# Filler matmuls on the tensor engine in the neighbourhood-attention loop, to keep its clock up

A Trainium2 kernel in raw Bass, reviewed for correctness before it was run.

## The reference

~~~python
import numpy as np
import jax
import jax.numpy as jnp
def _softmax(x, axis=-1):
    return jax.nn.softmax(x, axis=axis)
def _gelu(x):
    return jax.nn.gelu(x, approximate=True)
def _silu(x):
    return jax.nn.silu(x)
def _sigmoid(x):
    return jax.nn.sigmoid(x)
def _layernorm(x, axis=-1, eps=1e-05):
    m = jnp.mean(x, axis=axis, keepdims=True)
    v = jnp.var(x, axis=axis, keepdims=True)
    return (x - m) / jnp.sqrt(v + eps)
def _scatter_add(tgt, idx, src, axis=0):
    return tgt.at[idx].add(src)
def _segment_sum(src, seg, n):
    return jax.ops.segment_sum(src, seg, n)
kernel_name = 'mk_conv_attn_hybrid_d2_conv_nhwc128_r2_5cfb89'
def setup_inputs(seed: int=0):
    np.random.seed(seed)
    _w = jnp.asarray
    def _rec_inputs():
        import jax
        import jax.numpy as jnp
        _gk = jax.random.key(seed)
        x = -0.000929 + 1 * jax.random.normal(jax.random.fold_in(_gk, 1), (2, 32, 32, 64), jnp.float32)
        return x
    x = _rec_inputs()
    def _L0_conv_setup():
        import jax, jax.numpy as jnp
        import numpy as np
        NUM_HEADS = 4
        KERNEL = 7
        def _layernorm(x, g, b, eps=1e-05):
            m = x.mean(-1, keepdims=True)
            v = ((x - m) ** 2).mean(-1, keepdims=True)
            return (x - m) * jax.lax.rsqrt(v + eps) * g + b
        def _window_idx(L, k):
            start = np.clip(np.arange(L) - k // 2, 0, L - k)
            idx = start[:, None] + np.arange(k)[None, :]
            rel = idx - np.arange(L)[:, None] + (k - 1)
            return (jnp.asarray(idx), jnp.asarray(rel))
        def _neighborhood_attention(x, qkv_w, qkv_b, rpb, proj_w, proj_b):
            B, H, W, C = x.shape
            nh, k = (NUM_HEADS, KERNEL)
            hd = C // nh
            qkv = (x @ qkv_w + qkv_b).reshape(B, H, W, 3, nh, hd)
            qkv = jnp.transpose(qkv, (3, 0, 4, 1, 2, 5))
            q = qkv[0] * hd ** (-0.5)
            key = qkv[1]
            val = qkv[2]
            idx_i, rel_i = _window_idx(H, k)
            idx_j, rel_j = _window_idx(W, k)
            kwin = key[:, :, idx_i][:, :, :, :, idx_j]
            vwin = val[:, :, idx_i][:, :, :, :, idx_j]
            attn = jnp.einsum('nhijc,nhiajbc->nhijab', q, kwin)
            bias = rpb[:, rel_i][..., rel_j]
            bias = jnp.transpose(bias, (0, 1, 3, 2, 4))
            attn = attn + bias[None]
            attn = jax.nn.softmax(attn.reshape(B, nh, H, W, k * k), axis=-1)
            attn = attn.reshape(B, nh, H, W, k, k)
            out = jnp.einsum('nhijab,nhiajbc->nhijc', attn, vwin)
            out = jnp.transpose(out, (0, 2, 3, 1, 4)).reshape(B, H, W, C)
            return out @ proj_w + proj_b
        B, H, W, C = (2, 32, 32, 64)
        hidden = int(C * 4.0)
        k2 = 2 * KERNEL - 1
        key = jax.random.key(seed)
        ks = jax.random.split(key, 8)
        s = 0.02
        return {'x': jax.random.normal(ks[0], (B, H, W, C), jnp.float32), 'norm1_g': jnp.ones((C,), jnp.float32), 'norm1_b': jnp.zeros((C,), jnp.float32), 'qkv_w': jax.random.normal(ks[1], (C, 3 * C), jnp.float32) * s, 'qkv_b': jnp.zeros((3 * C,), jnp.float32), 'rpb': jax.random.normal(ks[2], (NUM_HEADS, k2, k2), jnp.float32) * s, 'proj_w': jax.random.normal(ks[3], (C, C), jnp.float32) * s, 'proj_b': jnp.zeros((C,), jnp.float32), 'norm2_g': jnp.ones((C,), jnp.float32), 'norm2_b': jnp.zeros((C,), jnp.float32), 'fc1_w': jax.random.normal(ks[4], (C, hidden), jnp.float32) * s, 'fc1_b': jnp.zeros((hidden,), jnp.float32), 'fc2_w': jax.random.normal(ks[5], (hidden, C), jnp.float32) * s, 'fc2_b': jnp.zeros((C,), jnp.float32)}
    _L0_conv_all = _L0_conv_setup()
    _L0_conv_in = {k: v for k, v in _L0_conv_all.items() if k in ('norm1_g', 'norm1_b', 'qkv_w', 'qkv_b', 'rpb', 'proj_w', 'proj_b', 'norm2_g', 'norm2_b', 'fc1_w', 'fc1_b', 'fc2_w', 'fc2_b')}
    del _L0_conv_all
    def _L1_attn_setup():
        import jax, jax.numpy as jnp
        import numpy as np
        EMB = 64
        HEADS = 8
        B, T = (4, 1024)
        key = jax.random.key(seed)
        ks = jax.random.split(key, 6)
        s_in = 1.0 / np.sqrt(EMB)
        s_un = 1.0 / np.sqrt(EMB * HEADS)
        return {'x': jax.random.normal(ks[0], (B, T, EMB), dtype=jnp.float32), 'Wq': jax.random.normal(ks[1], (EMB, EMB * HEADS), dtype=jnp.float32) * s_in, 'Wk': jax.random.normal(ks[2], (EMB, EMB * HEADS), dtype=jnp.float32) * s_in, 'Wv': jax.random.normal(ks[3], (EMB, EMB * HEADS), dtype=jnp.float32) * s_in, 'Wu': jax.random.normal(ks[4], (EMB * HEADS, EMB), dtype=jnp.float32) * s_un, 'bu': jnp.zeros((EMB,), dtype=jnp.float32)}
    _L1_attn_all = _L1_attn_setup()
    _L1_attn_in = {k: v for k, v in _L1_attn_all.items() if k in ('Wq', 'Wk', 'Wv', 'Wu', 'bu')}
    del _L1_attn_all
    def _L1_ffn_setup():
        import jax, jax.numpy as jnp
        import numpy as np
        NB, NOPS = (33, 19)
        D, H = (64, 256)
        B, S = (8, 512)
        CARRY_OPS = [0, 1, 2, 10, 11, 12, 13]
        def _build_masks():
            am = np.zeros((NB, NOPS), dtype=bool)
            fm = np.zeros((NB, NOPS), dtype=bool)
            fm[0, :] = True
            for b in range(1, 8):
                am[b, CARRY_OPS] = True
                fm[b, CARRY_OPS] = True
            am[8, [14, 15, 8, 9]] = True
            fm[8, [14, 15, 8, 9]] = True
            for b in range(16, 32):
                fm[b, [3, 4]] = True
            am[32, [10, 11, 12, 13]] = True
            fm[32, [5, 6, 7, 2, 4, 10, 11, 12, 13]] = True
            return (jnp.asarray(am), jnp.asarray(fm))
        key = jax.random.key(seed)
        ks = jax.random.split(key, 9)
        sd = 1.0 / np.sqrt(D)
        sh = 1.0 / np.sqrt(H)
        am, fm = _build_masks()
        return {'x': jax.random.normal(ks[0], (B, S, D), jnp.float32), 'ffn_w1': jax.random.normal(ks[1], (NB, NOPS, D, H), jnp.float32) * sd, 'ffn_b1': jnp.zeros((NB, NOPS, H), jnp.float32), 'ffn_w2': jax.random.normal(ks[2], (NB, NOPS, H, D), jnp.float32) * sh, 'ffn_b2': jnp.zeros((NB, NOPS, D), jnp.float32), 'wq': jax.random.normal(ks[3], (NB, NOPS, D, D), jnp.float32) * sd, 'wk': jax.random.normal(ks[4], (NB, NOPS, D, D), jnp.float32) * sd, 'wv': jax.random.normal(ks[5], (NB, NOPS, D, D), jnp.float32) * sd, 'wo': jax.random.normal(ks[6], (NB, NOPS, D, D), jnp.float32) * sd, 'attn_mask': am, 'ffn_mask': fm}
    _L1_ffn_all = _L1_ffn_setup()
    _L1_ffn_in = {k: v for k, v in _L1_ffn_all.items() if k in ('ffn_w1', 'ffn_b1', 'ffn_w2', 'ffn_b2', 'wq', 'wk', 'wv', 'wo', 'attn_mask', 'ffn_mask')}
    del _L1_ffn_all
    return {'x': x, 'L0_conv_norm1_g': _L0_conv_in['norm1_g'], 'L0_conv_norm1_b': _L0_conv_in['norm1_b'], 'L0_conv_qkv_w': _L0_conv_in['qkv_w'], 'L0_conv_qkv_b': _L0_conv_in['qkv_b'], 'L0_conv_rpb': _L0_conv_in['rpb'], 'L0_conv_proj_w': _L0_conv_in['proj_w'], 'L0_conv_proj_b': _L0_conv_in['proj_b'], 'L0_conv_norm2_g': _L0_conv_in['norm2_g'], 'L0_conv_norm2_b': _L0_conv_in['norm2_b'], 'L0_conv_fc1_w': _L0_conv_in['fc1_w'], 'L0_conv_fc1_b': _L0_conv_in['fc1_b'], 'L0_conv_fc2_w': _L0_conv_in['fc2_w'], 'L0_conv_fc2_b': _L0_conv_in['fc2_b'], 'L1_attn_Wq': _L1_attn_in['Wq'], 'L1_attn_Wk': _L1_attn_in['Wk'], 'L1_attn_Wv': _L1_attn_in['Wv'], 'L1_attn_Wu': _L1_attn_in['Wu'], 'L1_attn_bu': _L1_attn_in['bu'], 'L1_ffn_ffn_w1': _L1_ffn_in['ffn_w1'], 'L1_ffn_ffn_b1': _L1_ffn_in['ffn_b1'], 'L1_ffn_ffn_w2': _L1_ffn_in['ffn_w2'], 'L1_ffn_ffn_b2': _L1_ffn_in['ffn_b2'], 'L1_ffn_wq': _L1_ffn_in['wq'], 'L1_ffn_wk': _L1_ffn_in['wk'], 'L1_ffn_wv': _L1_ffn_in['wv'], 'L1_ffn_wo': _L1_ffn_in['wo'], 'L1_ffn_attn_mask': _L1_ffn_in['attn_mask'], 'L1_ffn_ffn_mask': _L1_ffn_in['ffn_mask']}
def reference(x, L0_conv_norm1_g, L0_conv_norm1_b, L0_conv_qkv_w, L0_conv_qkv_b, L0_conv_rpb, L0_conv_proj_w, L0_conv_proj_b, L0_conv_norm2_g, L0_conv_norm2_b, L0_conv_fc1_w, L0_conv_fc1_b, L0_conv_fc2_w, L0_conv_fc2_b, L1_attn_Wq, L1_attn_Wk, L1_attn_Wv, L1_attn_Wu, L1_attn_bu, L1_ffn_ffn_w1, L1_ffn_ffn_b1, L1_ffn_ffn_w2, L1_ffn_ffn_b2, L1_ffn_wq, L1_ffn_wk, L1_ffn_wv, L1_ffn_wo, L1_ffn_attn_mask, L1_ffn_ffn_mask):
    import jax
    import jax.numpy as jnp
    def _L0_conv_ref(x, norm1_g, norm1_b, qkv_w, qkv_b, rpb, proj_w, proj_b, norm2_g, norm2_b, fc1_w, fc1_b, fc2_w, fc2_b):
        import jax, jax.numpy as jnp
        import numpy as np
        NUM_HEADS = 4
        KERNEL = 7
        def _layernorm(x, g, b, eps=1e-05):
            m = x.mean(-1, keepdims=True)
            v = ((x - m) ** 2).mean(-1, keepdims=True)
            return (x - m) * jax.lax.rsqrt(v + eps) * g + b
        def _window_idx(L, k):
            start = np.clip(np.arange(L) - k // 2, 0, L - k)
            idx = start[:, None] + np.arange(k)[None, :]
            rel = idx - np.arange(L)[:, None] + (k - 1)
            return (jnp.asarray(idx), jnp.asarray(rel))
        def _neighborhood_attention(x, qkv_w, qkv_b, rpb, proj_w, proj_b):
            B, H, W, C = x.shape
            nh, k = (NUM_HEADS, KERNEL)
            hd = C // nh
            qkv = (x @ qkv_w + qkv_b).reshape(B, H, W, 3, nh, hd)
            qkv = jnp.transpose(qkv, (3, 0, 4, 1, 2, 5))
            q = qkv[0] * hd ** (-0.5)
            key = qkv[1]
            val = qkv[2]
            idx_i, rel_i = _window_idx(H, k)
            idx_j, rel_j = _window_idx(W, k)
            kwin = key[:, :, idx_i][:, :, :, :, idx_j]
            vwin = val[:, :, idx_i][:, :, :, :, idx_j]
            attn = jnp.einsum('nhijc,nhiajbc->nhijab', q, kwin)
            bias = rpb[:, rel_i][..., rel_j]
            bias = jnp.transpose(bias, (0, 1, 3, 2, 4))
            attn = attn + bias[None]
            attn = jax.nn.softmax(attn.reshape(B, nh, H, W, k * k), axis=-1)
            attn = attn.reshape(B, nh, H, W, k, k)
            out = jnp.einsum('nhijab,nhiajbc->nhijc', attn, vwin)
            out = jnp.transpose(out, (0, 2, 3, 1, 4)).reshape(B, H, W, C)
            return out @ proj_w + proj_b
        h = _neighborhood_attention(_layernorm(x, norm1_g, norm1_b), qkv_w, qkv_b, rpb, proj_w, proj_b)
        x = x + h
        y = _layernorm(x, norm2_g, norm2_b)
        y = jax.nn.gelu(y @ fc1_w + fc1_b, approximate=False)
        y = y @ fc2_w + fc2_b
        return x + y
    def _L1_attn_ref(x, Wq, Wk, Wv, Wu, bu):
        import jax, jax.numpy as jnp
        import numpy as np
        EMB = 64
        HEADS = 8
        B, T = (4, 1024)
        b, t, e = x.shape
        h = HEADS
        scale = e ** (-0.25)
        q = (x @ Wq).reshape(b, t, h, e) * scale
        k = (x @ Wk).reshape(b, t, h, e) * scale
        v = (x @ Wv).reshape(b, t, h, e)
        dot = jnp.einsum('bqhe,bkhe->bhqk', q, k)
        att = jax.nn.softmax(dot, axis=-1)
        out = jnp.einsum('bhqk,bkhe->bqhe', att, v).reshape(b, t, h * e)
        return out @ Wu + bu
    def _L1_ffn_ref(x, ffn_w1, ffn_b1, ffn_w2, ffn_b2, wq, wk, wv, wo, attn_mask, ffn_mask):
        import jax, jax.numpy as jnp
        import numpy as np
        NB, NOPS = (33, 19)
        D, H = (64, 256)
        B, S = (8, 512)
        CARRY_OPS = [0, 1, 2, 10, 11, 12, 13]
        def _build_masks():
            am = np.zeros((NB, NOPS), dtype=bool)
            fm = np.zeros((NB, NOPS), dtype=bool)
            fm[0, :] = True
            for b in range(1, 8):
                am[b, CARRY_OPS] = True
                fm[b, CARRY_OPS] = True
            am[8, [14, 15, 8, 9]] = True
            fm[8, [14, 15, 8, 9]] = True
            for b in range(16, 32):
                fm[b, [3, 4]] = True
            am[32, [10, 11, 12, 13]] = True
            fm[32, [5, 6, 7, 2, 4, 10, 11, 12, 13]] = True
            return (jnp.asarray(am), jnp.asarray(fm))
        scale = jnp.asarray(1.0 / np.sqrt(D), x.dtype)
        def step(h, p):
            op = jnp.argmax(h[0, 0, :NOPS])
            q = h @ p['wq'][op]
            k = h @ p['wk'][op]
            v = h @ p['wv'][op]
            attn = jax.nn.softmax(jnp.einsum('bqd,bkd->bqk', q, k) * scale, axis=-1)
            y = jnp.einsum('bqk,bkd->bqd', attn, v) @ p['wo'][op]
            h = jnp.where(p['am'][op], y, h)
            z = jax.nn.relu(h @ p['w1'][op] + p['b1'][op]) @ p['w2'][op] + p['b2'][op]
            h = jnp.where(p['fm'][op], z, h)
            return (h, None)
        xs = {'w1': ffn_w1, 'b1': ffn_b1, 'w2': ffn_w2, 'b2': ffn_b2, 'wq': wq, 'wk': wk, 'wv': wv, 'wo': wo, 'am': attn_mask, 'fm': ffn_mask}
        out, _ = jax.lax.scan(step, x, xs)
        return out
    def _gn(v, G=32, eps=1e-05):
        B_, H_, W_, C_ = v.shape
        g = v.reshape(B_, H_, W_, G, C_ // G)
        m = jnp.mean(g, axis=(1, 2, 4), keepdims=True)
        s = jnp.var(g, axis=(1, 2, 4), keepdims=True)
        return ((g - m) / jnp.sqrt(s + eps)).reshape(v.shape)
    def _ln_c(v, eps=1e-06):
        m = jnp.mean(v, axis=-1, keepdims=True)
        s = jnp.var(v, axis=-1, keepdims=True)
        return (v - m) / jnp.sqrt(s + eps)
    def _ln_t(v, eps=1e-05):
        m = jnp.mean(v, axis=-1, keepdims=True)
        s = jnp.var(v, axis=-1, keepdims=True)
        return (v - m) / jnp.sqrt(s + eps)
    def _to_tokens(v):
        B_, H_, W_, C_ = v.shape
        return v.reshape(B_, H_ * W_, C_)
    def _from_tokens(t, like):
        return t.reshape(like.shape)
    x = _L0_conv_ref(x, L0_conv_norm1_g, L0_conv_norm1_b, L0_conv_qkv_w, L0_conv_qkv_b, L0_conv_rpb, L0_conv_proj_w, L0_conv_proj_b, L0_conv_norm2_g, L0_conv_norm2_b, L0_conv_fc1_w, L0_conv_fc1_b, L0_conv_fc2_w, L0_conv_fc2_b)
    t = _to_tokens(x)
    t = t + _L1_attn_ref(_ln_t(t), L1_attn_Wq, L1_attn_Wk, L1_attn_Wv, L1_attn_Wu, L1_attn_bu)
    t = t + _L1_ffn_ref(_ln_t(t), L1_ffn_ffn_w1, L1_ffn_ffn_b1, L1_ffn_ffn_w2, L1_ffn_ffn_b2, L1_ffn_wq, L1_ffn_wk, L1_ffn_wv, L1_ffn_wo, L1_ffn_attn_mask, L1_ffn_ffn_mask)
    x = _from_tokens(t, x)
    return x
_drawn_inputs = setup_inputs
def setup_inputs(seed=0):
    import zlib
    import numpy as np
    out = dict(_drawn_inputs(seed))
    spreads = {'L0_conv_norm1_g': (1.0, 0.6),
     'L0_conv_norm1_b': (0.0, 0.8),
     'L0_conv_qkv_b': (0.0, 0.428),
     'L0_conv_proj_b': (0.0, 0.1),
     'L0_conv_norm2_g': (1.0, 0.6),
     'L0_conv_norm2_b': (0.0, 2.0),
     'L0_conv_fc1_b': (0.0, 0.341),
     'L0_conv_fc2_b': (0.0, 0.1),
     'L1_attn_bu': (0.0, 0.1),
     'L1_ffn_ffn_b1': (0.0, 0.1),
     'L1_ffn_ffn_b2': (0.0, 0.1)}
    factors = {'L0_conv_qkv_w': 8.0,
     'L0_conv_rpb': 8.0,
     'L0_conv_proj_w': 3.396,
     'L1_ffn_wq': 3.912,
     'L1_ffn_wk': 3.83}
    for name, (base, spread) in spreads.items():
        noise = np.random.default_rng([zlib.crc32(name.encode()), seed]).standard_normal(out[name].shape)
        drawn = base * np.exp(spread * noise) if base else spread * noise
        out[name] = jnp.asarray(drawn.astype(out[name].dtype))
    for name, factor in factors.items():
        out[name] = (out[name] * factor).astype(out[name].dtype)
    return out
~~~

## The kernel before

This version passed the check below.

Parts that the change does not touch are left out, as marked.

~~~python
from contextlib import ExitStack
import numpy as np
import concourse.bass as bass
from concourse import mybir
F32 = mybir.dt.float32
F16 = mybir.dt.float16
I32 = mybir.dt.int32
U8 = mybir.dt.uint8
ALU = mybir.AluOpType
ACT = mybir.ActivationFunctionType
AX = mybir.AxisListType
P = 128
B, HH, WW, C = 2, 32, 32, 64
TOK = HH * WW
NT = TOK // P
BLK = 512
NB = TOK // BLK
EPS = 1e-5
NEG = -1e30
NH0, WIN = 4, 7
HD0 = C // NH0
ROWS = P // WW
REL = 2 * WIN - 1
HID = 4 * C
NTILE = B * NT
UN0 = NTILE * NH0
NH1 = 8
NPAIR = NH1 // 2
GRP = 8
QT = BLK // P
NSTEP, NOPS = 33, 19
FH = 256
NONE = 4 * 64
LN = 6
ROUNDS = (3, 3, 4)
NCTL = 12
QKV_LOADS = 16 * (2 + 2)
W_LOADS = 16 * (3 + 9)
def window_keys(t):
    first = min(max(ROWS * t - WIN // 2, 0), HH - WIN)
    last = min(max(ROWS * t + ROWS - 1 - WIN // 2, 0), HH - WIN) + WIN - 1
    return first, last - first + 1, (0 if t == 0 else 2 if t == NT - 1 else 1)
def key_chunks(t):
    first, rows, kind = window_keys(t)
    at, n = first * WW, rows * WW
    out = []
    while n > 0:
        k = min(P, n)
        slot = NT + at // P if kind == 0 else (at - WW) // P
        out.append((at, k, slot))
        at, n = at + k, n - k
    return out
VTILES = [(WW + P * j, min(P, TOK - WW - P * j)) for j in range(NT)] + [(0, P), (P, 3 * WW)]
LAG_SUM, LAG_DRAIN, LAG_PROJ, LAG_WEIGH = 6, 7, 8, 9
YH = 4
LAG_PV, LAG_OUT, LAG_Y, LAG_YD = 10, 18, 19, 22
def build(nc, a, out):
    ctx = ExitStack()
    with ctx:
        def sb(name, shape, dt=F32):
            return ctx.enter_context(nc.sbuf_tensor(name, shape, dt))
        def sem(name):
            return ctx.enter_context(nc.semaphore(name))
        PS = ctx.enter_context(nc.psum_tensor("PS", [P, 8, 512], F32))
        LO, HI, OB, YB = PS[:, 4, :], PS[:, 5, :], PS[:, 6, :], PS[:, 7, :]
        ident = sb("ident", [P, P])
        shift = sb("shift", [REL, 2, WW])
        colmask = sb("colmask", [WW, WW])
        steps4 = sb("steps4", [1, NSTEP])
        opfrac = sb("opfrac", [1, NOPS])
        wqkv = sb("wqkv", [C + 1, 3, C])
        wqk0 = sb("wqk0", [C + 1, 2, NH0, 2, HD0])
        low_rows = sb("low_rows", [P, 1])
        norm = sb("norm", [C, 4])
        rpbT = sb("rpbT", [REL, NH0 * REL])
        pw0 = sb("pw0", [P, NH0 * C + NH0])
        yh = sb("yh", [P, YH, NH0, C])
        yh2 = sb("yh2", [P, 2, C])
        yh1 = sb("yh1", [P, C])
        rinv0 = sb("rinv0", [P, 2, NH0])
        pb0 = sb("pb0", [P, C])
        fc1 = sb("fc1", [C, HID])
        fb1 = sb("fb1", [P, 2])
        fc2 = sb("fc2", [P, 2, C])
        fb2 = sb("fb2", [P, C])
        bu1 = sb("bu1", [P, C])
        wu0 = sb("wu0", [P, NPAIR, C])
        wu1 = sb("wu1", [P, NPAIR, 2, C])
        w1 = sb("w1", [P, 3, NH1, C])
        mix = sb("mix", [P, NPAIR, 2, C])
        wqk = sb("wqk", [P, 2, NH1, 2, C], F16)
        xall = sb("xall", [P, B * NT, C])
        x2 = sb("x2", [P, B * NT, C])
        xn = sb("xn", [P, 2, NT, C])
        xsq = sb("xsq", [P, NT, C])
        mean = sb("mean", [P, NT])
        var = sb("var", [P, NT])
        rstd = sb("rstd", [P, NT])
        minus_half = sb("minus_half", [P, NT])
        xb = sb("xb", [P, B * NT, C])
        q0S = sb("q0S", [P, B, 2, TOK], F16)
        k0S = sb("k0S", [P, B, TOK], F16)
        OT0 = sb("OT0", [P, 2, P])
        aS = sb("aS", [P, B * TOK], F16)
        aT = sb("aT", [C, B * TOK])
        prob = sb("prob", [P, 4, TOK])
        negm = sb("negm", [P, 4])
        sbias = sb("sbias", [P, 3, (WIN + ROWS - 1) * WW])
        rsum = sb("rsum", [P, 4])
        rinv = sb("rinv", [P, 4])
        V = sb("V", [P, B * NT, P])
        PT = sb("PT", [P, 2, 2, NT, BLK])
        OT = sb("OT", [P, 2, BLK])
        qS = sb("qS", [P, 2, 2, B * TOK], F16)
        kS = sb("kS", [P, 2, B * TOK], F16)
        sums = sb("sums", [P, 2 * B, QT, 2])
        weight = sb("weight", [P, 2 * B, QT, 2])
        yw = sb("yw", [P, QT, 2, C])
        mask8 = sb("mask8", [1, 2, NSTEP, NOPS], U8)
        codes = sb("codes", [1, NSTEP, NOPS])
        codew = sb("codew", [1, NSTEP, NOPS])
        code = sb("code", [1, NSTEP])
        key = sb("key", [1, NSTEP])
        dead = sb("dead", [1, NSTEP])
        row = sb("row", [1, C])
        top = sb("top", [1, 1])
        cand = sb("cand", [1, NOPS])
        opf = sb("opf", [1, 1])
        nextf = sb("nextf", [1, 1])
        count_i = sb("count_i", [1, NSTEP], I32)
        control = sb("control", [1, NSTEP + 1, 2], I32)
        ws = sb("ws", [C, 3, C])
        wsS = sb("wsS", [P, 2, 3, 2, C], F16)
        wos = sb("wos", [P, C])
        w1s = sb("w1s", [C, FH])
        w1S = sb("w1S", [P, 2, FH], F16)
        w2s = sb("w2s", [P, 2, C])
        b1s = sb("b1s", [P, 2])
        b2s = sb("b2s", [P, 1])
        PTrow = PT[:, :, :, :, :].rearrange("p g l k q -> p (g l k q)")
        hS = aS
        Z = PTrow[:, 0:2 * B * TOK].rearrange("p (h t) -> p h t", h=2)
        used = [0]
        def part_of_PT(*shape):
            n, names = int(np.prod(shape)), "abcdef"[:len(shape)]
            used[0] += n
            return PTrow[:, used[0] - n:used[0]].rearrange(
                f"p ({' '.join(names)}) -> p {' '.join(names)}", **dict(zip(names, shape)))
        tall = part_of_PT(NH0 * REL, WW)[0:WW]
        tabs = [part_of_PT(NH0, n, WW) for n in (WIN, WIN + ROWS - 1, WIN)]
        PT0 = part_of_PT(2 * NH0, 3, P)
        used[0] = 2 * NT * BLK
        G0 = part_of_PT(2, TOK)
        xT = part_of_PT(B, TOK)[0:C + 1]
        V0 = part_of_PT(B, NT + 2, NH0, 32)
        wT = part_of_PT(3, NPAIR, 2, C)
        gate = sem("gate")
        x_loaded = [sem(f"x_loaded_{img}") for img in range(B)]
        zeroed = sem("zeroed")
        qkv_loaded = sem("qkv_loaded")
        rpb_loaded = sem("rpb_loaded")
        w_loaded = sem("w_loaded")
        late_loaded = sem("late_loaded")
        ident_made = sem("ident_made")
        ones_made = sem("ones_made")
        pool_chain = sem("pool_chain")
        consts_made = sem("consts_made")
        bias_expanded = sem("bias_expanded")
        bias_masked = sem("bias_masked")
        heads_doubled = sem("heads_doubled")
        tables_made = sem("tables_made")
# ... lines 172 to 218 left out
        NF = dict(lo=B * NB + 2, hi=B * NB + 2)
# ... lines 220 to 223 left out
        SIDE = []
# ... lines 225 to 254 left out
        SUM_STEP = 39
# ... lines 256 to 305 left out
        UP, GP = 2 * B * GRP, 2 * B
        TURN, SUM, PROJ = 3, 12, 21
        DRAIN, OUT_DRAIN, Y_DRAIN = 2, 18, 22
        PIECES = [("q", lane, img * NB + b) for img in range(B) for lane in range(2) for b in range(NB)]
        NPC = len(PIECES)
        HALF = NPC // B
        ROUTED = [(what, lane, b) for what in ("k", "q") for lane in range(2) for b in range(NB)]
        ROUTED += [("v", None, b) for b in range(NB)]
        STATE_STEPS = (2, 4)
        common_steps = [1, 3, 8, 10] + [17, 19, 24, 26]
        N_SPLIT, N_FSPLIT = 4 + len(ROUTED), 2 + B * NB
        first_steps = [8, 9, 10, 11] + common_steps[HALF:]
        MLP_STEPS, ADD_STEP, DIVIDE_STEP, INPUT_STEP = 4, 3, 6, 7
# ... lines 319 to 327 left out
        def pe_attention(pe, s, base, ngroups, y_of):
# ... lines 329 to 340 left out
            def turn(u):
                pe.wait_ge(s["scaled"], bu + (u + 1))
                for half, bank, filled, drained in ((0, LO, "lo_turned", "lo_drained"),
# ... lines 344 to 346 left out
                    for k in range(4):
                        kt = 4 * half + k
                        tr = pe.transpose(bank[:, k * P:(k + 1) * P],
                                          prob[:, u % 3, kt * P:(kt + 1) * P], ident[:, :])
                    tr.then_inc(s[filled], 1)
            def values(g, k):
# ... lines 353 to 380 left out
        def _(pe):
# ... lines 382 to 387 left out
            def turn_norm(what, img, k, twice=False):
                pe.wait_ge(normed, k)
                for blk in range(NB):
                    def tr(bank):
                        for j in range(QT):
                            t = blk * QT + j
                            n, src = (P, V[:, img * NT + t, :]) if twice else (C, xn[:, (k - 1) % 2, t, :])
                            m = pe.transpose(bank[0:n, j * P:(j + 1) * P], src, ident[:, :])
                        return m
                    fill((what, img, blk), tr)
            def queries_keys(what, img):
                w = wqk0[:, "qk".index(what)].rearrange("c h l d -> c (h l d)")
                for blk in range(NB):
                    if what == "q":
                        side_wait(pe, ("x", img, blk))
                    fill((what, img, blk), lambda bank: pe.matmul(
                        bank, w, xT[:, img, blk * BLK:(blk + 1) * BLK],
                        start=True, stop=True))
            def value_tiles(img):
                for n, tiles in enumerate((range(NT), range(NT, NT + 2))):
                    def go(bank):
                        for m, j in enumerate(tiles):
                            t0, k = VTILES[j]
                            mm = pe.matmul(bank[0:k, m * C:(m + 1) * C], xT[:, img, t0:t0 + k], wqkv[:, 2, :],
                                           start=True, stop=True)
                        return mm
                    fill(("v", img, n), go)
            def hidden(img, blk):
                side_wait(pe, ("y", img, blk))
                for half in range(2):
                    fill(("h", img, 2 * blk + half), lambda bank: pe.matmul(
                        bank, fc1[:, half * P:(half + 1) * P], xT[0:C, img, blk * BLK:(blk + 1) * BLK],
                        start=True, stop=True))
            def mlp(img, tiles):
                def go(bank):
                    for t in tiles:
                        for half in range(2):
                            mm = pe.matmul(bank[:, t * C:(t + 1) * C], G0[:, half, t * P:(t + 1) * P],
                                           fc2[:, half, :], start=(half == 0), stop=(half == 1))
                    return mm
                if tiles[0] == 0:
                    side_wait(pe, ("h", img, 3))
                if tiles[-1] == NT - 1:
                    go(side_bank(("mlp", img, 0))).then_inc(side_filled, 1)
                else:
                    go(side_bank(("mlp", img, 0)))
            def turn_weights(n):
                def go(bank):
                    for pair in range(NPAIR):
                        m = pe.transpose(bank[:, pair * P:(pair + 1) * P],
                                         w1[:, n, 2 * pair:2 * pair + 2, :].rearrange("p h c -> p (h c)"), ident[:, :])
                    return m
                fill(("wT", 0, n), go)
            def mix_weights(lane):
                rows = slice(C * lane, C * lane + C)
                for n in range(2):
                    side_wait(pe, ("wT", 0, n))
                def go(bank):
                    for pair in range(NPAIR):
                        m = pe.matmul(bank[:, pair * C:(pair + 1) * C],
                                      wT[rows, 0, pair].rearrange("p a c -> p (a c)"), wT[rows, 1, pair, 0, :],
                                      start=True, stop=True)
                    return m
                fill(("mix", 0, lane), go)
            def fold_values():
                side_wait(pe, ("wT", 0, 2))
                def go(bank):
                    for pair in range(NPAIR):
                        for lane in range(2):
                            rows = slice(C * lane, C * lane + C)
                            m = pe.matmul(bank[rows, pair * C:(pair + 1) * C], wT[rows, 2, pair, 0, :],
                                          wu0[rows, pair, :], start=True, stop=True)
                    return m
                fill(("wu", 0, 0), go)
            pe.wait_ge(rpb_loaded, 16)
            pe.wait_ge(consts_made, 1)
            for j in range(WW):
                bank, slot = 4 + j // 9, j % 9
                mm = pe.matmul(PS[0:WW, bank, slot * NH0 * REL:(slot + 1) * NH0 * REL],
                               shift[:, :, :].rearrange("c a m -> c (a m)")[:, WW - 1 - j:2 * WW - 1 - j],
                               rpbT[:, :], start=True, stop=True)
            mm.then_inc(bias_expanded, 1)
            pe.wait_ge(ident_made, 1)
            turn_norm("x", 0, 1)
            pe.wait_ge(heads_doubled, 1)
            pe.wait_ge(ones_made, 1)
            queries_keys("q", 0)
            queries_keys("k", 0)
            value_tiles(0)
            side_wait(pe, ("k", 0, 0))
            side_wait(pe, ("v", 0, 1))
            pe.wait_ge(bias_masked, 1)
            pe.wait_ge(w_loaded, W_LOADS)
            def nat_score(u):
                T, h = u // NH0, u % NH0
                img, t = T // NT, T % NT
                first, rows, kind = window_keys(t)
                if u >= 2:
                    pe.wait_ge(c0["biased"], u - 1)
                if u == UN0 // B:
                    side_wait(pe, ("k", 1, 0))
                    side_wait(pe, ("k", 1, 1))
                hr = slice(32 * h, 32 * h + 32)
                for part in range(2):
                    mm = pe.matmul(PS[:, u % 2, 0:rows * WW], q0S[hr, img, part, t * P:(t + 1) * P],
                                   k0S[hr, img, first * WW:(first + rows) * WW],
                                   start=(part == 0), stop=(part == 1))
                mm.then_inc(c0["scored"], 1)
            def nat_turn(u):
                pe.wait_ge(c0["exped"], u + 1)
                half = ("lo", "hi")[u % 2]
                bank = (LO, HI)[u % 2]
                if u >= 2:
                    pe.wait_ge(c0[half + "_drained"], u // 2)
                for n, (_, k, _) in enumerate(key_chunks(u // NH0 % NT)):
                    tr = pe.transpose(bank[:, n * P:(n + 1) * P], prob[:, u % 3, n * P:(n + 1) * P], ident[:, :])
                tr.then_inc(c0[half + "_turned"], 1)
            def nat_values(T):
                for half in ("lo", "hi"):
                    pe.wait_ge(c0[half + "_drained"], NH0 // 2 * (T + 1))
                if T == NT:
                    side_wait(pe, ("v", 1, 1))
                if T >= 1:
                    pe.wait_ge(c0["out_drained"], T)
                chunks = key_chunks(T % NT)
                for n, (_, k, slot) in enumerate(chunks):
                    for h in range(NH0):
                        mm = pe.matmul(OB[32 * h:32 * h + 32, 0:P], V0[0:k, T // NT, slot, h, :],
                                       PT0[0:k, (T * NH0 + h) % (2 * NH0), n, :],
                                       start=(n == 0), stop=(n == len(chunks) - 1))
                mm.then_inc(c0["out_summed"], 1)
            def nat_project(T):
                if T:
                    pe.wait_ge(c0["y_drained"], T)
                pe.wait_ge(c0["out_drained"], T + 1)
                pe.matmul(YB[:, 0:NH0 * C + NH0], OT0[:, T % 2, :], pw0[:, :], start=True, stop=True)\
                  .then_inc(c0["y_filled"], 1)
            pe.wait_ge(consts_made, 3)
            nat_score(0)
            nat_score(1)
            for i in range(UN0 + LAG_PROJ - NH0 + 1):
                if i + 2 < UN0:
                    nat_score(i + 2)
                if 1 <= i <= UN0:
                    nat_turn(i - 1)
                if i >= LAG_SUM and (i - LAG_SUM) % NH0 == 0 and (i - LAG_SUM) // NH0 < NTILE:
                    nat_values((i - LAG_SUM) // NH0)
                if i >= LAG_PROJ and (i - LAG_PROJ) % NH0 == 0:
                    nat_project((i - LAG_PROJ) // NH0)
                if i == at_step["x", 1][0]:
                    turn_norm("x", 1, 2)
                if i == at_step["q", 1][0]:
                    queries_keys("q", 1)
                if i == at_step["k", 1][0]:
                    queries_keys("k", 1)
                if i == at_step["v", 1][0]:
                    value_tiles(1)
                if i == at_step["wT", 0][0]:
                    pe.wait_ge(weights_loaded, 16 * 8)
                    turn_weights(0)
                    turn_weights(1)
                if i == at_step["wk", 0][0]:
                    turn_weights(2)
                    mix_weights(0)
                if i == at_step["mix", 0][0]:
                    mix_weights(1)
                if i == at_step["wu", 0][0]:
                    fold_values()
                if i == at_step["y", 0][0]:
                    turn_norm("y", 0, 3)
                if i == at_step["h", 0][0]:
                    hidden(0, 0)
                if i == at_step["H", 0][0]:
                    hidden(0, 1)
                if 0 <= i - at_step["mlp", 0][0] < NT // 2:
                    mlp(0, range(2 * (i - at_step["mlp", 0][0]), 2 * (i - at_step["mlp", 0][0]) + 2))
                if i == at_step["a", 0][0]:
                    turn_norm("a", 0, 4, twice=True)
            pe.wait_ge(weights_split, 1)
            def project(pair, n, bank):
                _, lane, blk = PIECES[n]
                for part in range(2):
                    w = wqk[:, part, bass.ds(pair * 2 + lane, 1), :, :]
                    m = pe.matmul(bank, w.rearrange("p h a c -> p (h a c)"), aS[:, blk * BLK:(blk + 1) * BLK],
                                  start=(part == 0), stop=(part == 1))
                m.then_inc(piece_filled, 1)
            pe.wait_ge(c0["biased"], UN0)
            side_wait(pe, ("a", 0, 1))
            for n in range(HALF):
                project(0, n, PS[:, n, :])
            turn_norm("y", 1, 5)
            hidden(1, 0)
            hidden(1, 1)
            def rest_of_stage1(i):
                if i < MLP_STEPS:
                    k = NT // MLP_STEPS
                    mlp(1, range(k * i, k * i + k))
                if i == INPUT_STEP:
                    turn_norm("a", 1, 6, twice=True)
            def glob_pair(pair, steps=range(UP), cur=True, prev=True, last=False, beside=None):
                bu, bg, bp = (product(pair, k, pe) for k in (UP, GP, NPC))
                nxt = pair + 1 if isinstance(pair, int) else pe.snap(pair + 1)
                before = pair - 1 if isinstance(pair, int) else pe.snap(pair - 1)
                def live(index):
                    return cur if index >= 0 else prev
                for i in steps:
                    if cur:
                        if i in (0, UP // B):
                            pe.wait_ge(piece_drained, bp + (HALF if i == 0 else NPC))
                            pe.sem_inc(gate, 1)
                        if i >= 2 or prev:
                            pe.wait_ge(c1["exped"], bu + (i - 1))
                        lane, q0, k0 = i % 2, i // 2 * P, i // (UP // B) * TOK
                        for part in range(2):
                            for j in range(NB):
                                mm = pe.matmul(scores2[i % 2][:, j * BLK:(j + 1) * BLK], qS[:, part, lane, q0:q0 + P],
                                               aS[:, k0 + j * BLK:k0 + (j + 1) * BLK],
                                               start=(part == 0), stop=(part == 1))
                        mm.then_inc(c1["scored"], 1)
                    u = i - TURN
                    if live(u):
                        pe.wait_ge(c1["exped"], bu + (u + 1))
                        for half, bank, turned, drained in ((0, LO, "lo_turned", "lo_drained"),
                                                            (1, HI, "hi_turned", "hi_drained")):
                            if u >= 1 or prev:
                                pe.wait_ge(c1[drained], bu + u)
                            for k in range(4):
                                kt = 4 * half + k
                                tr = pe.transpose(bank[:, k * P:(k + 1) * P],
                                                  prob[:, u % 4, kt * P:(kt + 1) * P], ident[:, :])
                            tr.then_inc(c1[turned], 1)
                    g = (i - SUM) // GRP
                    k = i - SUM - GRP * g
                    if live(g) and k < NT - 1:
                        if k == 0:
                            pe.wait_ge(c1["lo_drained"], bu + GRP * (g + 1))
                            pe.wait_ge(c1["hi_drained"], bu + GRP * (g + 1))
                            if g >= 1 or prev:
                                pe.wait_ge(c1["out_drained"], bg + g)
                        for kt in (k, k + 1)[:2 if k == NT - 2 else 1]:
                            for lane in range(2):
                                cols = slice(64 * lane, 64 * lane + 64)
                                mm = pe.matmul(OB[cols, :], V[:, g % GP // 2 * NT + kt, cols],
                                               PT[:, g % 2, lane, kt, :], start=(kt == 0), stop=(kt == NT - 1))
                        if kt == NT - 1:
                            mm.then_inc(c1["out_summed"], 1)
                    for m in pieces_at(i, pair, last) if cur else ():
                        if isinstance(pair, int) and pair == 0 and m == 0:
                            side_wait(pe, ("a", 1, 0))
                            side_wait(pe, ("a", 1, 1))
                        pe.wait_ge(piece_drained, bp + (HALF + m))
                        g = (i - PROJ - 1) // GRP
                        if not pieces_at(i - 1, pair, last) and live(g):
                            pe.wait_ge(c1["y_drained"], bg + (g + 1))
                        pe.sem_inc(gate, 1)
                        project(pair if m < HALF else nxt, (HALF + m) % NPC, YB)
                    g = (i - PROJ) // GRP
                    if (i - PROJ) % GRP == 0 and live(g):
                        pe.wait_ge(c1["out_drained"], bg + (g + 1))
                        if cur:
                            pe.wait_ge(piece_drained, bp + (HALF + pieces_before(i, pair, last)))
# ... lines 649 to 653 left out
                        for j in range(QT):
                            mm = pe.matmul(YB[:, j * P:(j + 1) * P], OT[:, g % 2, j * P:(j + 1) * P],
                                           wu1[:, bass.ds(p, 1), :, :].rearrange("p n l c -> p (n l c)"),
                                           start=True, stop=True)
                        mm.then_inc(c1["y_filled"], 1)
                    if beside:
                        beside(i)
            glob_pair(0, prev=False, beside=rest_of_stage1)
            with pe.Fori(1, NPAIR - 1) as pair:
                glob_pair(pair)
            glob_pair(NPAIR - 1, last=True)
            def turn_state(blk):
                which, bank = (("lo", PS[:, 0, :]), ("hi", PS[:, 1, :]), ("lo", LO), ("hi", HI))[blk]
                for j in range(QT):
                    m = pe.transpose(bank[0:C, j * P:(j + 1) * P], xn[:, blk // NB, (blk % NB) * QT + j, :], ident[:, :])
                m.then_inc(r3[which + "_filled"], 1)
            def show_row(bank=YB):
                pe.transpose(bank[0:1, 0:C], aT[:, 0:1], ident[0:C, 0:C]).then_inc(row_turned, 1)
            for i in range(PROJ + GRP * (GP - 1) - UP + 1):
                if i == STATE_STEPS[0]:
# ... lines 674 to 684 left out
            def attend(na, step, slot):
# ... lines 686 to 708 left out
                def y_of(g, bg):
                    for lane in range(2):
# ... lines 711 to 715 left out
                        pe.sem_inc(gate, 1)
                        pe.matmul(YB[0:C, :], wos[64 * lane:64 * lane + 64, :], OT[64 * lane:64 * lane + 64, g % 2, :],
                                  start=True, stop=True).then_inc(c2["y_filled"], 1)
                pe_attention(pe, c2, base, 2, y_of)
                pe.wait_ge(c2["y_drained"], by + 4)
# ... lines 721 to 758 left out
            for blk in range(B * NB):
# ... lines 760 to 762 left out
                for j in range(QT):
                    t = blk * QT + j
                    m = pe.transpose(bank[:, j * C:(j + 1) * C], aT[:, t * P:(t + 1) * P], ident[0:C, 0:C])
                m.then_inc(re[which + "_filled"], 1)
        def act_attention(act, s, base, ngroups):
# ... lines 768 to 787 left out
        def _(act):
            def column(name):
                return a[name].rearrange("(c o) -> c o", o=1)
            act.dma_start(rpbT[:, :], a["L0_conv_rpb"].rearrange("h r c -> c (h r)"), allow_slow_non_contiguous=True)\
               .then_inc(rpb_loaded, 16)
            act.dma_start(norm[:, 0:1], column("L0_conv_norm1_g")).then_inc(qkv_loaded, 16)
# ... lines 794 to 796 left out
            act.dma_start(fb1[:, :], a["L0_conv_fc1_b"].rearrange("(h p) -> p h", p=P),
                          allow_slow_non_contiguous=True).then_inc(w_loaded, 16)
            act.wait_ge(qkv_loaded, QKV_LOADS)
            for n, sc in enumerate((-(HD0 ** -0.5), 1.0)):
# ... lines 801 to 847 left out
            for i in range(UN0 + LAG_DRAIN - NH0 + 1):
# ... lines 849 to 860 left out
                if i >= LAG_DRAIN and (i - LAG_DRAIN) % NH0 == 0:
                    T = (i - LAG_DRAIN) // NH0
# ... lines 863 to 905 left out
            def rest_of_stage1(i):
                if i == INPUT_STEP:
                    drain_a(1)
            def glob_pair(pair, steps=range(UP), cur=True, prev=True, last=False, beside=None):
                bu, bg, bp = (product(pair, k, act) for k in (UP, GP, NPC))
                def live(index):
                    return cur if index >= 0 else prev
                for i in steps:
# ... lines 914 to 920 left out
                    for m in pieces_at(i, pair, last) if cur else ():
                        act.wait_ge(piece_filled, bp + (HALF + m + 1))
                        high_part(PIECES[(HALF + m) % NPC], YB)
                    if beside:
                        beside(i)
# ... lines 926 to 936 left out
            with act.Fori(1, NPAIR - 1) as pair:
                glob_pair(pair)
            glob_pair(NPAIR - 1, last=True)
            def drain_state(img, bank):
                act.wait_ge(r3["lo_filled"], img + 1)
# ... lines 942 to 984 left out
        def _(pool):
# ... lines 986 to 1008 left out
            pool.sem_inc(consts_made, 1)
            link(pool.memset(ident[:, :], 0.0))
            link(pool.affine_select(out=ident[:, :], in_=ident[:, :], compare_op=ALU.not_equal, fill=1.0, base=0,
                                    pattern=[[-1, P]], channel_multiplier=1))
            pool.sem_inc(ident_made, 1)
# ... lines 1014 to 1058 left out
        def dve_attention(dve, s, base, ngroups, y_out):
            n = GRP * ngroups
            bu, bg = base(n), base(ngroups)
            for i in range(n + LAG_YD + 2):
                if i < n:
                    dve.wait_ge(s["scored"], bu + (i + 1))
                    dve.tensor_reduce(negm[:, i % 4:i % 4 + 1], scores2[i % 2], AX.X, ALU.max, negate=True)\
                       .then_inc(s["maxed"], 1)
                if 1 <= i <= n:
# ... lines 1068 to 1085 left out
        def _(dve):
# ... lines 1087 to 1150 left out
            def weigh_heads(T):
                dve.wait_ge(c0["y_filled"], T + 1)
                dve.reciprocal(rinv0[:, T % 2, :], YB[:, NH0 * C:NH0 * C + NH0]).then_inc(c0["inverted"], 1)
                if T >= YH:
                    dve.wait_ge(summed, T - YH + 1)
                dve.wait_ge(c0["inverted"], T + 1)
                dve.tensor_tensor(yh[:, T % YH], YB[:, 0:NH0 * C].rearrange("p (h c) -> p h c", h=NH0),
                                  rinv0[:, T % 2, :].rearrange("p (h o) -> p h o", o=1).to_broadcast([P, NH0, C]),
                                  ALU.mult).then_inc(c0["y_drained"], 1)
# ... lines 1160 to 1189 left out
            dve.wait_ge(ident_made, 1)
            second = ident[:, :].rearrange("p (h l d) -> p h l d", h=NH0, l=2)[:, :, 1, :]
            dve.tensor_reduce(low_rows[:, :], second, AX.XY, ALU.add, negate=True).then_inc(low_rows_made, 1)
            dve.wait_ge(low_rows_made, 1)
            drain_q(0)
# ... lines 1195 to 1201 left out
            for i in range(UN0 + LAG_WEIGH - NH0 + 1):
# ... lines 1203 to 1244 left out
                if i == LN3_STEP:
                    divide(4, twice=True)
                if i == at_step["a", 0][1]:
                    drain_a(0)
# ... lines 1249 to 1270 left out
            def rest_of_stage1(i):
# ... lines 1272 to 1276 left out
                if i == DIVIDE_STEP:
                    divide(6, twice=True)
                if i == INPUT_STEP:
                    drain_a(1)
                    dve.wait_ge(biased, B + 1)
            def glob_pair(pair, steps=range(UP), cur=True, prev=True, last=False, beside=None):
                bu, bg, bp, bw = (product(pair, k, dve) for k in (UP, GP, NPC, 3 * GP))
                def live(index):
                    return cur if index >= 0 else prev
                for i in steps:
                    if cur:
                        dve.wait_ge(c1["scored"], bu + (i + 1))
                        dve.tensor_reduce(negm[:, i % 4:i % 4 + 1], scores2[i % 2], AX.X, ALU.max, negate=True)\
                           .then_inc(c1["maxed"], 1)
                    for m in pieces_at(i - 1, pair, last) if cur else ():
                        if len(pieces_at(i - 1, pair, last)) == 1:
                            dve.wait_ge(piece_high, bp + (HALF + m + 1))
                            low_part(PIECES[(HALF + m) % NPC], YB)
                    u = i - DRAIN - 1
                    if live(u):
# ... lines 1297 to 1301 left out
                    if (i - Y_DRAIN) % GRP == 0 and live(g):
# ... lines 1303 to 1305 left out
                        dve.wait_ge(weighed, bw + (3 * g + 1))
                        dve.tensor_tensor(yw[:, :, :, :], YB.rearrange("p (t l c) -> p t l c", t=QT, l=2),
                                          weight[:, slot].rearrange("p t (l o) -> p t l o", o=1)
                                          .to_broadcast([P, QT, 2, C]), ALU.mult).then_inc(c1["y_drained"], 1)
# ... lines 1310 to 1314 left out
                    for m in pieces_at(i, pair, last) if cur else ():
                        if len(pieces_at(i, pair, last)) > 1:
                            dve.wait_ge(piece_high, bp + (HALF + m + 1))
                            low_part(PIECES[(HALF + m) % NPC], YB)
                    if beside:
                        beside(i)
            glob_pair(0, prev=False, beside=rest_of_stage1)
            with dve.Fori(1, NPAIR - 1) as pair:
                glob_pair(pair)
            glob_pair(NPAIR - 1, last=True)
            cn = [0]
            def link(ins):
# ... lines 1327 to 1334 left out
            link(dve.memset(nextf[:, :], -4.0))
            def choose(now, bank=YB):
                base = now * NCTL
                n = [0]
# ... lines 1339 to 1385 left out
            def attend(na, step, slot):
# ... lines 1387 to 1396 left out
                def y_out(g, bg):
                    for lane in range(2):
                        dve.wait_ge(c2["y_filled"], by + (2 * g + lane + 1))
                        dve.tensor_copy(aT[:, lane * TOK + g * BLK:lane * TOK + (g + 1) * BLK], YB[0:C, :])\
                           .then_inc(c2["y_drained"], 1)
                dve_attention(dve, c2, base, 2, y_out)
# ... lines 1403 to 1427 left out
        def _(sp):
# ... lines 1429 to 1467 left out
            def feed(nf, step, slot):
# ... lines 1469 to 1472 left out
                sp.dma_start(b1s[:, :], w("ffn_b1").rearrange("s n (h p) -> p (s n h)", p=P),
                             allow_slow_non_contiguous=True).then_inc(ffn_loaded, 16)
                for part in range(2):
                    sp.dma_start(b2s[part * C:(part + 1) * C, :], w("ffn_b2").rearrange("s n (c o) -> (s n c) o", o=1))\
# ... lines 1477 to 1485 left out
def kernel(**inputs):
# ... lines 1487 to 1492 left out
    for name in inputs:
        v = _np.ascontiguousarray(inputs[name])
        arrays[f"in_{name}_dram"] = v
        args[name] = nc.dram_tensor(f"in_{name}_dram", v.shape, _mybir.dt.from_np(v.dtype), kind="ExternalInput").ap()
    out = nc.dram_tensor("out_0_dram", (2, 32, 32, 64), _mybir.dt.float32, kind="ExternalOutput").ap()
# ... lines 1498 to 1501 left out
~~~

## The change

The tensor engine waits often in the loop over the 64 neighbourhood-attention units, and its clock gate falls back to half rate after idle windows. The change issues a small fp16 matmul, `keep_busy`, before and after each `nat_turn`, so the array sees steady activity and the real matmuls run at full clock. The operands are the identity tile viewed as fp16. The unused result goes to the last `WARM = 240` columns of bank `YB`, beyond the 260 columns that `nat_project` fills, so no live value is overwritten.

~~~diff
--- before.py
+++ after.py
@@ -52,8 +52,9 @@
     return out
 VTILES = [(WW + P * j, min(P, TOK - WW - P * j)) for j in range(NT)] + [(0, P), (P, 3 * WW)]
 LAG_SUM, LAG_DRAIN, LAG_PROJ, LAG_WEIGH = 6, 7, 8, 9
 YH = 4
+WARM = 240
 LAG_PV, LAG_OUT, LAG_Y, LAG_YD = 10, 18, 19, 22
 def build(nc, a, out):
     ctx = ExitStack()
     with ctx:
@@ -521,16 +522,21 @@
                     pe.wait_ge(c0["y_drained"], T)
                 pe.wait_ge(c0["out_drained"], T + 1)
                 pe.matmul(YB[:, 0:NH0 * C + NH0], OT0[:, T % 2, :], pw0[:, :], start=True, stop=True)\
                   .then_inc(c0["y_filled"], 1)
+            warm = ident[:, :].bitcast(F16)
+            def keep_busy():
+                pe.matmul(YB[:, 512 - WARM:512], warm[:, 0:P], warm[:, 0:WARM], start=True, stop=True)
             pe.wait_ge(consts_made, 3)
             nat_score(0)
             nat_score(1)
             for i in range(UN0 + LAG_PROJ - NH0 + 1):
                 if i + 2 < UN0:
                     nat_score(i + 2)
                 if 1 <= i <= UN0:
+                    keep_busy()
                     nat_turn(i - 1)
+                    keep_busy()
                 if i >= LAG_SUM and (i - LAG_SUM) % NH0 == 0 and (i - LAG_SUM) // NH0 < NTILE:
                     nat_values((i - LAG_SUM) // NH0)
                 if i >= LAG_PROJ and (i - LAG_PROJ) % NH0 == 0:
                     nat_project((i - LAG_PROJ) // NH0)
~~~

## The check

The check is the build for the chip, then a run in the instruction-level simulator with its race detector on. The run must end, and the outputs must be finite and agree with the reference within bounds. The ways it can end:

A. it passes
B. a data race: two accesses to the same memory (SBUF, PSUM or DRAM) that nothing orders, a PSUM bank conflict among them
C. a semaphore race: a wait that different increments can meet, or an increment or clear that is not ordered with a wait and can change what the wait sees
D. deadlock or hang: instructions wait on each other for ever, whether the build finds the cycle, the simulator stops, or the run times out
E. NaN or inf turns up in an output or on the way
F. wrong values: finite, but they differ from the reference by more than the check allows
G. a read of memory that was never written or still holds another tile's data, or an access out of bounds
H. the build refuses the kernel: no space, an operand or instruction that the hardware rules do not allow, or a check of the builder such as low-precision accumulation
I. the chip stops the program with an error

## The review, before the run

**Bank YB, least trusted.** `YB` is `PS[:, 7, :]`, one 2 KiB bank. `nat_project(T)` writes columns 0 to 259 (`NH0 * C + NH0` = 260). `keep_busy` writes columns 272 to 511 on all 128 partitions. The bytes are disjoint, but the bank and all four quadrants are the same. The Trainium skill's PSUM page says that a TensorE write and a VectorE read of one bank and quadrant at the same time collide even at disjoint columns, so the order must hold per bank.

The reader is `weigh_heads(T)` on VectorE. After `dve.wait_ge(c0["y_filled"], T + 1)` it runs `reciprocal` on columns 256 to 259, then a `tensor_tensor` over columns 0 to 255. The latter ends with `.then_inc(c0["y_drained"], 1)`. The only shown wait on that semaphore in this loop is in `nat_project`: `pe.wait_ge(c0["y_drained"], T)`. `keep_busy` has no wait and no increment.

Trip by trip:
- `nat_project(T)` is issued at PE step 8 + 4T. The loop bound with `LAG_WEIGH = 9` puts `weigh_heads(T)` at DVE step 9 + 4T.
- PE step 9 + 4T starts with `nat_score(11 + 4T)`, which waits for `biased >= 10 + 4T`. That count comes from the bias add of unit 9 + 4T. The DVE loop body is not fully shown, but the add probably comes early in DVE step 9 + 4T, before the weighing.
- `keep_busy` then runs with nothing further to wait for. `nat_turn(8 + 4T)` waits for `exped >= 9 + 4T`, an earlier unit's exponential, which does not imply `y_drained`. The second `keep_busy` follows it.
- Real numbers for T = 0: projection at step 8, two filler writes to bank 7 at step 9, weighing at DVE step 9. The next wait for `y_drained >= 1` is at step 12.
- Step 10's `biased >= 11` probably orders later fillers behind the weighing. Near the end even that goes: from i = 62 there is no `nat_score`, so the fillers of step 62 have no new `biased` wait after `weigh_heads(13)` at DVE step 61.

So a PE write and DVE reads of bank 7 are unordered, and the window recurs for most tiles. The cure would be a wait for `y_drained` before each filler, or a bank that no other engine is reading.

**Checked and found safe.**
- Written-bits: `start=True` clears the bits of bank 7 but not its data. `nat_project` is a single `start=True, stop=True` matmul, so no open group is broken.
- Filler against filler, and filler against projection, are both PE writes in program order.
- Start-up use of bank 7 by the `bias_expanded` matmuls: `bias_masked` and the first `biased` counts are waited for before step 1 reaches a filler.
- Operands: `ident` is fully written, and PE has waited for `ident_made`. The fp16 view should have 256 columns, so `0:P` and `0:240` fit. fp32 1.0 is seen as 0 and 0x3F80 (1.875), which is finite.
- Output: 240 fp32 columns end exactly at column 512, within one bank.
- Semaphores: none are added, so no count changes and no cycle forms.
- Later stages: `project` into `YB` and the `y_filled` matmuls overwrite with `start=True`. Nothing shown reads the filler columns before that.
- Scores in banks 0 and 1, turns in 4 and 5, and values in 6 are not touched.

**Remaining doubts.** The build may not accept a width-changing `bitcast` on this access pattern. The detector might compare bytes only, in which case the disjoint columns would pass.

Chances: A 22%, B 68%, C 1%, D 1%, E 1%, F 2%, G 1%, H 3%, I 1%.

Forecast: B

## The result

The version failed with a data race.

~~~text
PsumBankConflict: PSUM bank conflict (core 0): DVE READ(PS) and the earlier PE WRITE(PS) both use PSUM bank 7, partitions 0-31, and nothing orders them: the earlier instruction is PE instruction #128 and engine DVE is only synchronized with PE instructions through #121. Two engines may not access one 2048-byte PSUM bank within the same 32-partition quadrant at the same time, reads included and whether or not their bytes overlap (here partitions 0-127 on PE and 0-127 on DVE): the bank is one single-ported RAM per partition and the hardware does not arbitrate. On trn2 the NEFF runs to completion and NRT reports TRAINIUM_NC_ERROR_TYPE_PSUM_COLLISION (NRT_EXEC_COMPLETED_WITH_ERR, code 1004), a colliding read can return corrupted data and a colliding Activation or DVE write is mostly dropped; measured for every pairing of a PE write, an Activation read or write and a DVE read or write in one block, clean across quadrants and across banks. Order the two with a semaphore wait, or put them on different banks. (neuron-cc's scheduler fences such pairs, in a pass concourse does not run; Tile serializes the accesses to each PSUM bank.)
Prior Instruction I-225 :  PE Matmult out=[dt.float32@PS_set+3856:[[4096, 128], [1, 240]]] in=[dt.float16@ident_set:[[256, 128], [1, 240]], dt.float16@ident_set:[[256, 128], [1, 128]]] start_tensor_calc=True stop_tensor_calc=True tile_size=(128, 128) tile_position=(0, 0) 
Current Instruction I-5660 : DVE Reciprocal wait:S[nat_y_filled]>=1 out=[dt.float32@rinv0_set:[[8, 128], [1, 4]]] in=[dt.float32@PS_set+3840:[[4096, 128], [1, 4]]]  update:S[nat_inverted]++1
~~~

## The repair

A later version passed the same check. Against the failing version:

~~~diff
--- before.py
+++ after.py
@@ -47,19 +47,19 @@
     while n > 0:
         k = min(P, n)
         slot = NT + at // P if kind == 0 else (at - WW) // P
         out.append((at, k, slot))
         at, n = at + k, n - k
     return out
 VTILES = [(WW + P * j, min(P, TOK - WW - P * j)) for j in range(NT)] + [(0, P), (P, 3 * WW)]
 LAG_SUM, LAG_DRAIN, LAG_PROJ, LAG_WEIGH = 6, 7, 8, 9
 YH = 4
-WARM = 240
+FILL = 256
 LAG_PV, LAG_OUT, LAG_Y, LAG_YD = 10, 18, 19, 22
 def build(nc, a, out):
     ctx = ExitStack()
     with ctx:
         def sb(name, shape, dt=F32):
             return ctx.enter_context(nc.sbuf_tensor(name, shape, dt))
         def sem(name):
             return ctx.enter_context(nc.semaphore(name))
         PS = ctx.enter_context(nc.psum_tensor("PS", [P, 8, 512], F32))
@@ -473,39 +473,44 @@
             pe.wait_ge(heads_doubled, 1)
             pe.wait_ge(ones_made, 1)
             queries_keys("q", 0)
             queries_keys("k", 0)
             value_tiles(0)
             side_wait(pe, ("k", 0, 0))
             side_wait(pe, ("v", 0, 1))
             pe.wait_ge(bias_masked, 1)
             pe.wait_ge(w_loaded, W_LOADS)
+            def keep_busy(bank):
+                filler = ident[:, :].bitcast(F16)
+                pe.matmul(bank[:, 0:FILL], filler[:, 0:P], filler[:, 0:FILL], start=True, stop=True)
             def nat_score(u):
                 T, h = u // NH0, u % NH0
                 img, t = T // NT, T % NT
                 first, rows, kind = window_keys(t)
                 if u >= 2:
                     pe.wait_ge(c0["biased"], u - 1)
                 if u == UN0 // B:
                     side_wait(pe, ("k", 1, 0))
                     side_wait(pe, ("k", 1, 1))
+                keep_busy(PS[:, u % 2, :])
                 hr = slice(32 * h, 32 * h + 32)
                 for part in range(2):
                     mm = pe.matmul(PS[:, u % 2, 0:rows * WW], q0S[hr, img, part, t * P:(t + 1) * P],
                                    k0S[hr, img, first * WW:(first + rows) * WW],
                                    start=(part == 0), stop=(part == 1))
                 mm.then_inc(c0["scored"], 1)
             def nat_turn(u):
                 pe.wait_ge(c0["exped"], u + 1)
                 half = ("lo", "hi")[u % 2]
                 bank = (LO, HI)[u % 2]
                 if u >= 2:
                     pe.wait_ge(c0[half + "_drained"], u // 2)
+                keep_busy(bank)
                 for n, (_, k, _) in enumerate(key_chunks(u // NH0 % NT)):
                     tr = pe.transpose(bank[:, n * P:(n + 1) * P], prob[:, u % 3, n * P:(n + 1) * P], ident[:, :])
                 tr.then_inc(c0[half + "_turned"], 1)
             def nat_values(T):
                 for half in ("lo", "hi"):
                     pe.wait_ge(c0[half + "_drained"], NH0 // 2 * (T + 1))
                 if T == NT:
                     side_wait(pe, ("v", 1, 1))
                 if T >= 1:
@@ -517,31 +522,26 @@
                                        PT0[0:k, (T * NH0 + h) % (2 * NH0), n, :],
                                        start=(n == 0), stop=(n == len(chunks) - 1))
                 mm.then_inc(c0["out_summed"], 1)
             def nat_project(T):
                 if T:
                     pe.wait_ge(c0["y_drained"], T)
                 pe.wait_ge(c0["out_drained"], T + 1)
                 pe.matmul(YB[:, 0:NH0 * C + NH0], OT0[:, T % 2, :], pw0[:, :], start=True, stop=True)\
                   .then_inc(c0["y_filled"], 1)
-            warm = ident[:, :].bitcast(F16)
-            def keep_busy():
-                pe.matmul(YB[:, 512 - WARM:512], warm[:, 0:P], warm[:, 0:WARM], start=True, stop=True)
             pe.wait_ge(consts_made, 3)
             nat_score(0)
             nat_score(1)
             for i in range(UN0 + LAG_PROJ - NH0 + 1):
                 if i + 2 < UN0:
                     nat_score(i + 2)
                 if 1 <= i <= UN0:
-                    keep_busy()
                     nat_turn(i - 1)
-                    keep_busy()
                 if i >= LAG_SUM and (i - LAG_SUM) % NH0 == 0 and (i - LAG_SUM) // NH0 < NTILE:
                     nat_values((i - LAG_SUM) // NH0)
                 if i >= LAG_PROJ and (i - LAG_PROJ) % NH0 == 0:
                     nat_project((i - LAG_PROJ) // NH0)
                 if i == at_step["x", 1][0]:
                     turn_norm("x", 1, 2)
                 if i == at_step["q", 1][0]:
                     queries_keys("q", 1)
                 if i == at_step["k", 1][0]:
~~~

## Which parts matter

Each of these was run through the same check:

- only the part of the repair at lines 536 to 538 (from `keep_busy()`) of the failing version: passed the check

## Why

**The fault.** `keep_busy` writes `YB[:, 512 - WARM:512]`, columns 272 to 511 of PSUM bank 7. It has no wait and no increment. `weigh_heads` reads columns 0 to 259 of the same bank on VectorE. The bytes are disjoint, but the conflict rule counts the bank and the 32-partition quadrant, and both instructions cover partitions 0 to 127.

One side is ordered: `dve.wait_ge(c0["y_filled"], T + 1)` puts the reads after `nat_project(T)`. For the other side, PE must wait for `y_drained`, or for something VectorE does after it, before it touches bank 7 again. In the code shown only `nat_project` waits for `y_drained` in this loop, four steps later. The fillers in between follow `y_filled` and precede the next `y_drained` wait.

**The numbers in the message.** They can be counted if each matmul or transpose is one PE instruction, waits are folded into them, and no `at_step` block falls in steps 0 to 8.

- Start-up: 32 shift matmuls, 8 transposes, 4 query and key matmuls, 10 value matmuls. That is 54.
- `nat_score(0)`, `nat_score(1)`, and `nat_score(2)` in step 0: 6, giving 60.
- Steps 1 to 8: 16 score matmuls, 16 fillers, and 4 × 2 + 4 × 3 = 20 transposes, giving 112.
- `nat_values(0)` in step 6: 2 chunks × 4 heads = 8, giving 120.
- `nat_project(0)` in step 8 is #121. That is the point through which VectorE is synchronised.
- Step 9: `nat_score(11)` is #122 and #123, the first filler #124, the three transposes of `nat_turn(8)` #125 to #127, the second filler #128.

So the named pair is the second filler of step 9 against the `Reciprocal` of `weigh_heads(0)`, whose printed wait is `S[nat_y_filled]>=1`. The first filler, #124, is unordered in the same way. PE passed `biased >= 10` and `exped >= 9` in that step, and neither implies that `weigh_heads(0)` has run.

**The repair.** Removing the two calls around `nat_turn(i - 1)` decides the matter: that part alone passed. It leaves `keep_busy` defined but never called, so it cures the race by giving up the filler work.

The rest of the repair brings the filler back in an ordered place. `keep_busy(PS[:, u % 2, :])` stands after the `biased` wait and writes the bank that the scores are about to overwrite. `keep_busy(bank)` stands after the `_drained` wait and writes the bank that the transposes are about to fill. Each filler therefore inherits a wait that already frees its bank of other engines. For `u < 2`, where those waits are skipped, it has the same standing as the real writes that follow. This is a true ordering and does not merely quiet the check.

The change from `WARM = 240` to `FILL = 256`, and the move of the definition, do not cure anything by themselves.

**Not settled.** No run shows whether either filler placement keeps the array's clock up. A `y_drained` wait before each filler in bank 7 is not run. It would order the pair, but parts of the VectorE loop are left out, so whether it could stall or close a cycle is open.

## On a chip

Yes, it could do harm. The Trainium skill's PSUM page reports that a TensorE write overlapping a VectorE read in one bank and quadrant raises `PSUM_COLLISION` (status 1004) even at disjoint columns, and that colliding readers mostly get wrong data, a smaller share of it for smaller reads. The values at risk here are the softmax denominators and head outputs. Whether the two overlap on a given run depends on timing, which nothing shown measures.

## The review in hindsight

The review named the fault and chose the right letter. The deciding step was to judge order per bank, not per column: "The bytes are disjoint, but the bank and all four quadrants are the same." It then noticed that "`keep_busy` has no wait and no increment" and set the steps side by side for T = 0: projection at step 8, fillers and weighing at step 9, next `y_drained` wait at step 12. The tool reported that very tile, in the wait `S[nat_y_filled]>=1`.

It guessed that the bias add precedes the weighing in VectorE's code. The run is consistent with that: the filler came after PE's wait for `biased >= 10`, yet ran before the reciprocal. Its doubt that the detector "might compare bytes only" is answered by the message, "reads included and whether or not their bytes overlap".

One soft spot is the proposed cure of waiting for `y_drained` before each filler. It was offered without checking what VectorE's step 9 itself waits for from PE.

## What to carry to other kernels

When a dummy or filler matmul is added, ask which other engine may be using its PSUM bank, not whether its columns are free: one bank and quadrant cannot be shared in time by two engines. A filler needs its own place in the bank's chain of waits. One place to consider is directly after an existing wait that frees a bank, before the real write that will overwrite the filler's output. Check as well that the bank holds no open accumulation group, because a filler with `start=True` clears the written-bits of the whole bank in the quadrants it writes, and that the filler's columns hold nothing still to be read. Between a "filled" increment and the "drained" wait that answers it, the producer must leave that bank alone in the quadrants being read, unless another wait is shown to order the write after the reads.
